# A change to a kernel

A Trainium2 kernel in raw Bass. Each change is traced through the code before it is run; then its result is given, and at the end why.

## The kernel

This version passes the check below. Parts that the changes do not touch are left out, as marked.

~~~python
import concourse.bass as bass
from concourse import mybir
from contextlib import ExitStack
B, D, H, HD = 4, 256, 16, 16
P = 128
G = D // P
TB = 128
CH = 32
NC = TB // CH
N = B * TB
KC = 4
HIST = KC - 1
E, EG, TOPG, TOPK, SCALING = 32, 4, 2, 8, 2.5
EI = 128
SHARED = 2
NS = 16
QB = 32
TILE = 256
EW = 2 * G * EI + D
F32, I32 = mybir.dt.float32, mybir.dt.int32
ALU, ACT, AX = mybir.AluOpType, mybir.ActivationFunctionType, mybir.AxisListType
STEP_MAGIC = 1.5 * 2.0 ** 20
TAKEN = -3.0e38
LOG_EXP = "natural_log_exp_and_others"
TILE_BANKS = {"T": (0,), "GU": (1, 2, 3), "YT": (4,)}
LAG = 2
class Ring:
    def __init__(self, full, empty):
        self.full, self.empty = full, empty
        self.used, self.place, self.turn = [0] * len(full), {}, {}
    def take(self, name, i, banks):
        turn = self.turn.get(banks, 0)
        bank = banks[turn % len(banks)]
        self.turn[banks] = turn + 1
        self.place[name, i] = bank, self.used[bank]
        self.used[bank] += 1
        return self.place[name, i]
    def filled(self, engine, name, i):
        bank, use = self.place[name, i]
        engine.wait_ge(self.full[bank], use + 1)
        return bank
    def emptied(self, engine, name, i):
        bank, use = self.place[name, i]
        engine.wait_ge(self.empty[bank], use + 1)
class Steps:
    def __init__(self, sem):
        self.sem, self.n = sem, 0
    def did(self, instruction):
        instruction.then_inc(self.sem, 1)
        self.n += 1
    def wait(self, engine, back=0):
        engine.wait_ge(self.sem, self.n - back)
def stages(j, NB):
    on = {s: j + ahead for s, ahead in (("A", 2), ("B", 1), ("C", 0), ("P", -1)) if 0 <= j + ahead < NB}
    if "P" in on and (on["P"] + 1) % (NB // 2) == 0:
        on["H"] = on["P"] // (NB // 2)
    return on
def network_kernel(nc, x, wproj, wo, wdelta, wb_state, wgate, wc_state, wshared, wexp, wquant, sel,
                   ident, heads, mean, drow, brow, gbrow, convw, onorm, alog, bdelta, lower, out):
    T = x.shape[1]
# ... lines 61 to 67 stand in the diff
    NQ = -(-NTH // P)
    ROWS = E * CAP + E * TILE
# ... lines 70 to 75 stand in the diff
            return ctx.enter_context(nc.sbuf_tensor(name, shape, dt))
        def sb1(name, shape, dt=F32):
            return first.enter_context(nc.sbuf_tensor(name, shape, dt))
        def sem(name):
            return ctx.enter_context(nc.semaphore(name))
        identity = sb("identity", [P, P])
        w_quant = sb("w_quant", [P, G, D])
        one_col = sb("one_col", [P, 1])
        zero_col = sb("zero_col", [P, 1])
        eps_col = sb("eps_col", [P, 1])
        eps5_col = sb("eps5_col", [P, 1])
        least_col = sb("least_col", [P, 1])
        less_col = sb("less_col", [P, 1])
# ... lines 89 to 95 stand in the diff
        ones_all = sb("ones_all", [P, P])
        macc = sb("macc", [P, NC + 1, E])
        ecap1 = sb("ecap1", [P, E])
        tile_no = sb("tile_no", [P, NQ])
        tab = sb("tab", [P, HALVES, P], I32)
        ztab = sb("ztab", [P, HALVES, E], I32)
        cnt = sb("cnt", [P, E])
        cnt_i = sb("cnt_i", [P, E], I32)
        ntile = sb("ntile", [P, E])
        t_incl = sb("t_incl", [P, E])
        cmp_t = sb("cmp_t", [P, NQ, E])
        mul_t = sb("mul_t", [P, NQ, E])
        tab_f = sb("tab_f", [P, 2, 4])
        zeros = sb("zeros", [P, 2 * D])
        w_delta = sb("w_delta", [P, G, D])
        w_bs = sb("w_bs", [P, G, 2 * NS])
        w_cs = sb("w_cs", [P, D])
        d_diag = sb("d_diag", [P, G, P])
        bias_row = sb("bias_row", [1, 2 * D])
        ones_mean = sb("ones_mean", [P, 2 * NS])
        b_delta = sb("b_delta", [P, G])
        qs = sb("qs", [P, NC * D // QB, 3])
        w_proj = sb1("w_proj", [P, G, 4, D])
        w_o = sb1("w_o", [P, G, D])
        w_gate = sb1("w_gate", [P, G, E])
        w_shared = sb1("w_shared", [P, SHARED, EW])
        ones_head = sb1("ones_head", [P, P])
        gbias_row = sb1("gbias_row", [P, E])
        conv_w = sb1("conv_w", [P, 3, G, KC])
        o_norm = sb1("o_norm", [P, 1])
        lower_tri = sb1("lower_tri", [P, EG, EG])
        eye = sb1("eye", [P, CH])
        caps = sb1("caps", [P, E])
        m_strict = sb1("m_strict", [P, CH])
        m_incl = sb1("m_incl", [P, CH])
        s_mask = sb1("s_mask", [P, 2 * HD])
        par = sb1("par", [P, 2])
        upto = sb1("upto", [P, P])
        before = sb1("before", [P, P])
        x_in = sb1("x_in", [P, NC, D])
        x_res = sb1("x_res", [P, NC, D])
        sq = sb1("sq", [P, 2 * G, N])
        xn = sq[:, 0:G, :].rearrange("p g (c d) -> p (g c) d", d=D)
        xT = sq[:, G:2 * G, :]
        raw = sb1("raw", [P, 3 * G, B, HIST + TB])
        conv = sb1("conv", [P, 3 * G, N])
        beta = sb1("beta", [P, G, N])
        nq = sb1("nq", [P, 2, 2, G, N])
        kne = sb1("kne", [P, 2, G, N])
        kt = sb1("kt", [P, 2, G, B, NC, 2 * HD])
        bv = sb1("bv", [P, 2, G, B, NC, 2 * HD])
        a_c = sb1("a_c", [P, CH, 2 * H])
        tu = sb1("tu", [P, 2, CH, CH])
        tmp = sb1("tmp", [P, 2 * 240])
        tt = sb1("tt", [P, 2, CH, 2 * H])
        pt = sb1("pt", [P, 2, NC, H, CH])
        r_sb = sb1("r_sb", [P, D])
        u_sb = sb1("u_sb", [P, D])
        s_sb = sb1("s_sb", [P, G, B, 2 * HD])
        o = sb1("o", [P, 2, G, NC, B, 2 * HD])
        sq_o = sb1("sq_o", [P, NC * D])
        oT = sb1("oT", [P, G, N])
        o_rs = sb1("o_rs", [P, NC * H])
        xn_r = sb1("xn_r", [P, NR, NC, D])
        xT1 = sb1("xT1", [P, G, N])
        h_s = sb1("h_s", [P, SHARED, N])
        stats, mv, std, off = ({ph: sb1(f"{name}_{ph}", [P, NC] + tail) for ph in ("pre", "route")}
                               for name, tail in (("stats", [6]), ("mv", [2]), ("std", []), ("off", [])))
        scores = sb1("scores", [P, NC, E])
        choice = sb1("choice", [P, NC, E])
        top_g = sb1("top_g", [P, NC, EG, 8])
        gsum = sb1("gsum", [P, NC, EG])
        cmp1 = sb1("cmp1", [P, NC, EG, EG])
        cmp2 = sb1("cmp2", [P, NC, EG, EG])
        gmask = sb1("gmask", [P, NC, EG])
        top8 = sb1("top8", [P, NC, 8])
        left = sb1("left", [P, NC, E])
        wsum = sb1("wsum", [P, NC])
        gw = sb1("gw", [P, NC, E])
        took = sb1("took", [P, NC, E])
        posv = sb1("posv", [P, NC, E])
        qa0, qb0, qc0 = kne[:, 0, 0, :], kne[:, 0, 1, :], kne[:, 1, 0, :]
        silu_s = sq_o[:, 0:N]
        oh1 = sq_o[:].rearrange("p (c k e) -> p c k e", c=NC, k=TOPK)
        first.close()
        NX, NW, NY, NX3, NH = 6, 6, 4, 4, 3
        SL = -(-(NTH + LAG - 30) // (HB - 2))
        xt = sb("xt", [P, NX, 2, D])
        wr = sb("wr", [P, NW, EW])
        xT2 = sb("xT2", [P, NH, G, TILE])
        sg2 = sb("sg2", [P, NH, TILE])
        h2 = sb("h2", [P, NH, TILE])
# ... lines 188 to 193 stand in the diff
        xa = sb("xa", [P, NC, D])
        xq = sb("xq", [P, NC, D])
        xT3 = sb("xT3", [P, G, N])
        sq3 = sb("sq3", [P, 2 * G, N])
        d_all = sb("d_all", [P, TB])
        d_a = sb("d_a", [P, TB])
        d_bx = sb("d_bx", [P, TB])
        hs = sb("hs", [P, TB])
        h_last = sb("h_last", [P, 1])
        qb = sb("qb", [P, NC * D])
        qc = sb("qc", [P, NC * D])
        quantT = sb("quantT", [P, G, N])
        for ph in ("tail", "quant"):
            for room, name, tail in ((stats, "stats", [6]), (mv, "mv", [2]), (std, "std", []), (off, "off", [])):
                room[ph] = sb(f"{name}_{ph}", [P, NC] + tail)
        ps = ctx.enter_context(nc.psum_tensor("ps", [P, 8, 512], F32))
        ST, AP, RU, QP = 3, 4, 6, 7
        s_const = sem("s_const")
        s_x = sem("s_x")
        s_xres = sem("s_xres")
        s_x1st = sem("s_x1st")
        s_xf = [sem(f"s_xf{n}") for n in range(8)]
        s_xe = [sem(f"s_xe{n}") for n in range(8)]
        ring = Ring(s_xf, s_xe)
        PHASES = ("pre", "route", "tail", "quant")
        s_var, s_ln, s_std, s_off, s_xn = ({ph: sem(f"{name}_{ph}") for ph in PHASES}
                                           for name in ("s_var", "s_ln", "s_std", "s_off", "s_xn"))
        s_init = sem("s_init")
        s_aneg = sem("s_aneg")
        s_ready = sem("s_ready")
        s_wqp = sem("s_wqp")
        s_wq = sem("s_wq")
        s_hist = sem("s_hist")
        s_conv = sem("s_conv")
        s_silu = sem("s_silu")
        s_sq = sem("s_sq")
        s_n2s = sem("s_n2s")
        s_nln = sem("s_nln")
        s_norm = sem("s_norm")
        s_kn = sem("s_kn")
        s_prod = sem("s_prod")
        s_kne = sem("s_kne")
        s_ap = sem("s_ap")
        s_apf = sem("s_apf")
        s_tt = sem("s_tt")
        s_r = sem("s_r")
        s_qs = sem("s_qs")
        s_kt = sem("s_kt")
        s_bv = sem("s_bv")
        s_oT = sem("s_oT")
        s_rev = sem("s_rev")
        s_tr = sem("s_tr")
        s_uev = sem("s_uev")
        s_ku = sem("s_ku")
        s_pu = sem("s_pu")
        s_sev = sem("s_sev")
        s_oev = sem("s_oev")
        s_osq = sem("s_osq")
        s_ored = sem("s_ored")
        s_oln = sem("s_oln")
        s_orn = sem("s_orn")
        s_on = sem("s_on")
        s_took = sem("s_took")
# ... lines 257 to 263 stand in the diff
        s_ztab = sem("s_ztab")
        s_zero = sem("s_zero")
        s_ends = [sem(f"s_ends{h}") for h in range(HALVES)]
        s_xt = [sem(f"s_xt{n}") for n in range(NX)]
        s_wr = [sem(f"s_wr{n}") for n in range(NW)]
        s_2s = sem("s_2s")
        s_ys = [sem(f"s_ys{n}") for n in range(NY)]
        s_x3 = [sem(f"s_x3{n}") for n in range(NX3)]
        s_yg = [sem(f"s_yg{n}") for n in range(2)]
        s_comb = sem("s_comb")
        s_spi = sem("s_spi")
        s_sp = sem("s_sp")
        s_da = sem("s_da")
        s_hs = sem("s_hs")
        s_store = sem("s_store")
        s_d3, s_dq = sem("s_d3"), sem("s_dq")
        constants = ((qa0.rearrange("p (o d) -> p o d", d=D), wquant), (identity[:], ident), (a_log[:], alog),
                     (o_norm[:], onorm), (w_proj[:], wproj), (conv_w[:], convw), (ones_head[:], heads),
                     (w_o[:], wo), (w_gate[:], wgate), (gbias_row[:], gbrow), (lower_tri[:], lower),
                     (w_shared[:], wshared), (w_delta[:], wdelta), (w_bs[:], wb_state),
                     (d_diag[:].rearrange("p k d -> p (k d)"), drow), (bias_row[:, 0:D], brow[0:1, :]),
                     (bias_row[:, D:2 * D], brow[0:1, :]),
                     (ones_mean[:], mean), (b_delta[:], bdelta))
        constants += tuple((w_cs[32 * b:32 * b + 32, :], wc_state[32 * b:32 * b + 32, b * D:(b + 1) * D])
# ... lines 288 to 294 stand in the diff
        def by_quadrant(dram, sbuf):
            for b in range(B):
                yield dram[b].rearrange("(c t) d -> t c d", t=CH), sbuf[quad(b)]
        @block.tensor
        def _(pe):
            pe.wait_ge(s_const, ALL_CONST)
            pe.wait_ge(s_ready, 1)
            for g in range(G):
                for n in range(G):
                    last = pe.transpose(ps[:, g, n * P:(n + 1) * P],
                                        qa0[:, n * D + g * P:n * D + (g + 1) * P], identity[:])
                last.then_inc(s_wqp, 1)
            pe.wait_ge(s_wq, 2)
            pe.matmul(ps[:, ST, 0:D], identity[:], zeros[:, 0:D], start=True, stop=True)
            def into(name, i):
                bank, use = ring.take(name, i, TILE_BANKS.get(name, banks))
                if use:
                    pe.wait_ge(s_xe[bank], use)
                return bank
            def done(last, bank):
                last.then_inc(s_xf[bank], 1)
            banks = (0, 1, 2)
            def turn_rows(name, i, src, *gs):
                for g in gs or range(G):
                    bank = into(f"{name}{g}", i)
                    for c in range(NC):
                        last = pe.transpose(ps[:, bank, c * P:(c + 1) * P], src[:, c, g * P:(g + 1) * P],
                                            identity[:])
                    done(last, bank)
            def pairs(i, c):
                pe.wait_ge(s_kne, 2 * (i + 1))
                pe.wait_ge(s_prod, i + 1)
                pe.wait_ge(s_apf, NC * i + c)
                for b in range(B):
                    for e in range(2):
                        for g in range(G):
                            at = slice(b * TB + c * CH, b * TB + (c + 1) * CH)
                            for q in range(4):
                                last = pe.matmul(ps[quad(q), AP + g, b * 128 + e * 64:b * 128 + e * 64 + 64],
                                                 kne[quad(q), e, g, at], nq[quad(q), i % 2, :, g, at],
                                                 start=True, stop=True)
                last.then_inc(s_ap, 1)
            def from_state(j, c):
                n = NC * j + c
                pe.wait_ge(s_prod, j + 1)
                pe.wait_ge(s_sev, n + 1)
                if n:
                    pe.wait_ge(s_uev, n)
                    pe.wait_ge(s_oev, n)
                for kind, bank in ((0, RU), (1, QP)):
                    for g in range(G):
                        for b in range(B):
                            for q in range(4):
                                last = pe.matmul(ps[quad(q), bank, 32 * (4 * g + b):32 * (4 * g + b) + 32],
                                                 nq[quad(q), j % 2, kind, g, b * TB + c * CH:b * TB + (c + 1) * CH],
                                                 s_sb[quad(q), g, b, :], start=kind == 0 or (g == 0 and b == 0),
                                                 stop=kind == 0, skip_group_check=kind == 1)
                    if kind == 0:
# ... lines 353 to 386 left out
            def input_turn(i, g):
                pe.wait_ge(s_xn["pre"], i + 1)
# ... lines 389 to 413 left out
            def route_turn(p, g):
                pe.wait_ge(s_xn["route"], p + 1)
                turn_rows("RT", p, xn_r[:, p % NR], g)
# ... lines 417 to 457 left out
            for j in range(-2, NB + 1):
                on = stages(j, NB)
                a, b_, p = on.get("A"), on.get("B"), on.get("P")
                A, Bs, C, Ps = a is not None, b_ is not None, "C" in on, p is not None
# ... lines 462 to 469 left out
                if Ps:
# ... lines 471 to 481 left out
                if Ps:
# ... lines 483 to 494 left out
                if Ps:
# ... lines 496 to 500 left out
                if Ps:
# ... lines 502 to 504 left out
                if Ps:
# ... lines 506 to 511 left out
                if Ps:
# ... lines 513 to 515 left out
                if Ps:
# ... lines 517 to 536 left out
                if Ps:
# ... lines 538 to 541 left out
                if Ps:
# ... lines 543 to 588 left out
            pe.wait_ge(s_tab, HALVES)
# ... lines 590 to 592 left out
            def delta_turns(i):
                pe.wait_ge(s_xn["tail"], i + 1)
# ... lines 595 to 622 left out
            def quant_turns(i):
                pe.wait_ge(s_xn["quant"], i + 1)
# ... lines 625 to 665 left out
            for i in range(NB):
                if i == HB - 2:
# ... lines 668 to 683 left out
                    slots(2)
                    deltas(i + 1)
                    slots(1)
                    inputs(i + 1)
                    slots(2)
                    means(i + 1)
                slots(SL - 15)
            quant_turns(NB - 1)
            quant_rows(NB - 1, 0, 1)
        @block.sync
        def _(sp):
            for dst, src in constants:
                sp.dma_start(dst, src).then_inc(s_const, 16)
            def load_x(i):
                if i:
                    sp.wait_ge(s_xn["pre"], i)
                for src, dst in by_quadrant(x[:, i * TB:(i + 1) * TB, :], x_in):
                    sp.dma_start(dst, src).then_inc(s_x, 16)
            def load_res(i):
                if i:
                    sp.wait_ge(s_x1, i)
                    sp.dma_start(x1s[i - 1], x_res[:].rearrange("p c d -> p (c d)")).then_inc(s_x1st, 16)
                    sp.wait_ge(s_x1st, 16 * i)
                if i < NB:
                    for src, dst in by_quadrant(x[:, i * TB:(i + 1) * TB, :], x_res):
                        sp.dma_start(dst, src).then_inc(s_xres, 16)
            load_x(0)
            load_x(1)
            load_res(0)
            sp.wait_ge(s_init, 1)
            for h in range(HALVES):
                for n in range(E):
                    sp.dma_start(xs[h][E * CAP + n * TILE:E * CAP + (n + 1) * TILE, :]
                                 .rearrange("(p r) d -> p (r d)", r=2), zeros[:]).then_inc(s_zero, 16)
            def clear_end(h, e):
                sp.wait_ge(s_ztab, h + 1)
                at = sp.value_load(ztab[0:1, h, e:e + 1], min_val=0, max_val=ROWS - TILE)
                sp.dma_start(xs[h][bass.ds(at, TILE), :].rearrange("(p r) d -> p (r d)", r=2), zeros[:])\
                    .then_inc(s_ends[h], 16)
            load_x(2)
            load_x(3)
            for j in range(1, NB + 1):
                if j + 3 < NB:
                    load_x(j + 3)
                load_res(j)
                if j == HB + 1:
                    for e in range(E):
                        clear_end(0, e)
# ... lines 732 to 738 stand in the diff
                if t >= NX:
                    ring.filled(sp, "T", t - NX)
                sp.dma_start(xt[:, t % NX].rearrange("p r d -> p (r d)"),
                             xs[h][bass.ds(at, TILE), :].rearrange("(p r) d -> p (r d)", r=2))\
                    .then_inc(s_xt[t % NX], 16)
                q = 4 + n // P
                e = sp.value_load(tab[q:q + 1, h, n % P:n % P + 1], min_val=0, max_val=E - 1)
                if t >= NW:
                    ring.filled(sp, "YT", t - NW)
                sp.dma_start(wr[:, t % NW, :], wexp[bass.ds(e, 1), :, :].rearrange("o p w -> p (o w)"))\
                    .then_inc(s_wr[t % NW], 16)
# ... lines 750 to 772 stand in the diff
                h = i // HB
                if i % HB == 0:
                    for n in range(NY):
                        pool.wait_ge(s_ys[n], 16 * (-(-(NTH * (h + 1) - n) // NY)))
                for c in range(NC):
                    n = NC * i + c
                    if n >= NG:
                        pool.wait_ge(s_comb, n - NG + 1)
                    for k in range(TOPK):
                        if fetched >= 2:
                            pool.wait_ge(s_yg[fetched % 2], 16 * (fetched // 2))
                        nc.gpsimd.indirect_dma_start(
                            yg[:, n % NG, k, :], None,
                            ys[h][:, :], bass.IndirectOffsetOnAxis(idx_y[:, i, c, k:k + 1], 0))\
                            .then_inc(s_yg[fetched % 2], 16)
                        fetched += 1
        @block.scalar
        def _(act):
            CONV_ORDER = (2, 3, 0, 1, 4, 5)
            def root(ph, i):
                nc.scalar.preload_act_table_set(LOG_EXP)
                act.wait_ge(s_var[ph], NC * (i + 1))
                nc.scalar.activation(std[ph][:], mv[ph][:, :, 1], ACT.Ln, bias=eps5_col[:]).then_inc(s_ln[ph], 1)
                act.wait_ge(s_ln[ph], i + 1)
                nc.scalar.activation(std[ph][:], std[ph][:], ACT.Exp, scale=-0.5).then_inc(s_std[ph], 1)
            def rows(ph, i, dst, src):
                act.wait_ge(s_off[ph], i + 1)
                for c in range(NC):
                    last = nc.scalar.activation(dst[:, c, :], src[:, c, :], ACT.Identity, bias=off[ph][:, c:c + 1],
                                                scale=std[ph][:, c:c + 1])
                last.then_inc(s_xn[ph], 1)
            def input_rows(i):
# ... lines 805 to 813 stand in the diff
                rows("tail", i, xa, x3[:, i % NX3])
            def empty(name, i, dst, func=ACT.Copy, **more):
                bank = ring.filled(act, name, i)
                src = ps[:, bank, :]
                if len(dst.shape) == 3:
                    src = src.rearrange("p (c d) -> p c d", c=dst.shape[1])
                nc.scalar.activation(dst, src, func, **more).then_inc(s_xe[bank], 1)
            act.wait_ge(s_const, ALL_CONST)
            nc.scalar.activation(a_neg[:], a_log[:], ACT.Exp).then_inc(s_aneg, 1)
            for g in range(G):
                act.wait_ge(s_wqp, g + 1)
                nc.scalar.activation(w_quant[:, g, :], ps[:, g, 0:D], ACT.Copy).then_inc(s_wq, 1)
            def key_halves(i):
                act.wait_ge(s_kn, i + 1)
                if i:
                    act.wait_ge(s_ap, NC * i)
                for e in range(2):
                    nc.scalar.activation(kne[:, e], conv[:, G:2 * G, :], ACT.Copy, scale=par[:, e:e + 1])\
                        .then_inc(s_kne, 1)
            def new_rows(j, c):
                n = NC * j + c
                act.wait_ge(s_pu, n + 1)
                if j >= 2:
                    act.wait_ge(s_oT, j - 1)
                nc.scalar.activation(o[:, j % 2, :, c].rearrange("p g b m -> p g (b m)"),
                                     ps[:, QP, 0:D].rearrange("p (g n) -> p g n", g=G), ACT.Copy).then_inc(s_oev, 1)
            def new_values(j, c):
                n = NC * j + c
                act.wait_ge(s_tr, n + 1)
                if n:
                    act.wait_ge(s_pu, n)
                    act.wait_ge(s_ku, n)
                nc.scalar.activation(u_sb[:], ps[:, RU, D:2 * D], ACT.Copy).then_inc(s_uev, 1)
            def history(i):
                nc.scalar.activation(raw[:, :, :, 0:HIST], raw[:, :, :, TB:TB + HIST], ACT.Copy).then_inc(s_hist, 1)
                act.wait_ge(s_hist, i + 1)
            def raws(i, *ns):
                for n in ns:
                    bank = ring.filled(act, f"PROJ{n}", i)
                    if i:
                        act.wait_ge(s_bv, i)
                    by_chunk = ps[:, bank, :].rearrange("p (c b t) -> p b c t", c=NC, b=B)
                    nc.scalar.activation(conv[:, n, :].rearrange("p (b c t) -> p b c t", b=B, c=NC), by_chunk,
                                         ACT.Copy, scale=conv_w[:, n // G, n % G, HIST:])
                    nc.scalar.activation(raw[:, n, :, HIST:].rearrange("p b (c t) -> p b c t", c=NC), by_chunk,
                                         ACT.Copy).then_inc(s_xe[bank], 1)
            def betas(i, *gs):
                act.wait_ge(s_prod, i)
                for g in gs:
# ... lines 863 to 884 left out
                                         bias=least_col[:]).then_inc(s_nln, 1)
                for n in range(2):
                    act.wait_ge(s_nln, 2 * i + n + 1)
                    nc.scalar.activation(sq[:, G * n:G * n + G, :], sq[:, G * n:G * n + G, :], ACT.Exp,
                                         scale=-0.5).then_inc(s_norm, 1)
            def squares(p):
                act.wait_ge(s_oev, NC * (p + 1))
                if p:
                    act.wait_ge(s_idx, p)
                nc.scalar.activation(sq_o[:], o[:, p % 2].rearrange("p g c b m -> p (g c b m)"), ACT.Square).then_inc(s_osq, 1)
            def inverses(p):
                nc.scalar.preload_act_table_set(LOG_EXP)
                act.wait_ge(s_ored, p + 1)
                nc.scalar.activation(o_rs[:], o_rs[:], ACT.Ln, bias=eps_col[:], scale=1.0 / HD).then_inc(s_oln, 1)
                act.wait_ge(s_oln, p + 1)
                nc.scalar.activation(o_rs[:], o_rs[:], ACT.Exp, scale=-0.5).then_inc(s_orn, 1)
            def halves(name, i, dst, *gs):
                for g in gs or range(G):
                    empty(f"{name}{g}", i, dst[:, g, :])
            def sigmoids(p):
                bank = ring.filled(act, "LG", p)
                nc.scalar.activation(scores[:], ps[:, bank, 0:NC * E].rearrange("p (c e) -> p c e", c=NC),
                                     ACT.Sigmoid).then_inc(s_xe[bank], 1)
            def gate(p, n):
                if n:
                    ring.emptied(act, f"SU{n - 1}", p)
                empty(f"SG{n}", p, silu_s, ACT.Silu)
            act.wait_ge(s_ready, 1)
            for j in range(-2, NB + 1):
                on = stages(j, NB)
                a, b_, p = on.get("A"), on.get("B"), on.get("P")
                A, Bs, C, Ps = a is not None, b_ is not None, "C" in on, p is not None
                if Bs:
                    key_halves(b_)
                if Ps:
                    squares(p)
                    inverses(p)
                if A:
                    root("pre", a)
                if C:
                    new_values(j, 0)
                if A:
                    input_rows(a)
                if Ps:
                    root("route", p)
                if A:
                    halves("XT", a, xT, 1)
                    halves("XT", a, xT, 0)
                if Ps:
# ... lines 934 to 939 stand in the diff
                    history(a)
                    raws(a, 3)
                    raws(a, 2)
                    raws(a, 0)
                if Ps:
                    halves("RT", p, xT1, 0)
                if A:
                    raws(a, 5)
                    raws(a, 1)
                if C:
                    new_values(j, 1)
                if Ps:
                    gate(p, 0)
                if A:
                    betas(a, 1)
                if C:
                    new_rows(j, 1)
                if A:
                    silus(a, 0)
                    raws(a, 4)
                if Ps:
                    gate(p, 1)
                    sigmoids(p)
                if A:
                    silus(a, 1)
                if C:
                    new_values(j, 2)
                if A:
                    betas(a, 0)
                if C:
                    new_rows(j, 2)
                if A:
                    silus(a, 2)
                    silus(a, 3)
                    raised(a, 0)
                    raised(a, 1)
                    silus(a, 4)
                    raised(a, 3)
                if C:
                    new_values(j, 3)
                if A:
                    raised(a, 2)
                    norms(a)
                    silus(a, 5)
                if C:
                    new_rows(j, 3)
            def tile_in(t):
                if t >= NH:
# ... lines 988 to 1077 left out
            for i in range(NB):
                if i == HB - 2:
# ... lines 1080 to 1104 left out
        def _(dve):
# ... lines 1106 to 1125 left out
            def quantize(qa, qb, qc, n, st, between=None):
# ... lines 1127 to 1130 left out
                st.did(V.tensor_scalar(qb.bitcast(I32), qa.bitcast(I32), 0x7FFFFFFF, None, ALU.bitwise_and))
# ... lines 1132 to 1144 left out
                st.did(V.tensor_scalar(qc.bitcast(I32), qb.bitcast(I32), 0x7F800000, None, ALU.bitwise_and))
# ... lines 1146 to 1276 left out
            def solve(j0, j1):
                for j in range(j0, j1):
                    rows = CH - 1 - j
                    part = tmp[:, 0:2 * rows * j].rearrange("p (s i k) -> p s i k", s=2, k=j)
                    sT.wait(dve)
                    sT.did(V.tensor_tensor(part, tu[:, :, j + 1:, j:j + 1].broadcast_to([P, 2, rows, j]),
                                           tu[:, :, j:j + 1, 0:j].broadcast_to([P, 2, rows, j]), ALU.mult))
# ... lines 1284 to 1310 left out
            def head_norm(p):
                dve.wait_ge(s_orn, p + 1)
                flat = o[:, p % 2].rearrange("p g c b m -> p (g c b m)")
                rows = flat.rearrange("p (n d) -> p n d", d=HD)
                V.tensor_tensor(rows, rows, o_rs[:].unsqueeze(2).broadcast_to([P, NC * H, HD]), ALU.mult)\
# ... lines 1316 to 1320 left out
            def residual(p):
# ... lines 1322 to 1328 left out
                norm_stats(x_res, "route", sP)
            def route_rows(p):
                offsets("route", p)
# ... lines 1332 to 1349 left out
                st.did(V.tensor_tensor(cmp2[:], cmp2[:], lower_tri[:].unsqueeze(1).broadcast_to([P, NC, EG, EG]),
                                       ALU.mult))
                st.wait(dve)
                st.did(V.tensor_tensor(cmp1[:], cmp1[:], cmp2[:], ALU.add))
                st.wait(dve)
                st.did(V.tensor_reduce(gmask[:], cmp1[:], AX.X, ALU.add))
                st.wait(dve)
                st.did(V.tensor_scalar(gmask[:], gmask[:], float(TOPG), None, ALU.is_lt))
                st.wait(dve)
                grouped = choice[:].rearrange("p c (g s) -> p (c g) s", s=S)
                st.did(V.tensor_tensor(grouped, grouped, gmask[:].rearrange("p c g -> p (c g)").unsqueeze(2)
                                       .broadcast_to([P, NC * EG, S]), ALU.mult))
                st.wait(dve)
                st.did(V.tensor_scalar(choice[:], choice[:], 0.0, None, ALU.add))
                st.wait(dve)
                for c in range(NC):
                    st.did(V.max(top8[:, c, :], choice[:, c, :]))
                for c in range(NC):
                    st.wait(dve, NC - 1)
                    st.did(V.match_replace(left[:, c, :], top8[:, c, :], choice[:, c, :], TAKEN))
                st.wait(dve)
                st.did(V.tensor_scalar(took[:], left[:], TAKEN, None, ALU.is_equal))
                if p:
                    st.did(V.tensor_copy(macc[:, 0, :], macc[:, NC, :]))
                st.wait(dve)
                for c in range(NC):
                    last = V.tensor_tensor(macc[:, c + 1, :], macc[:, c, :], took[:, c, :], ALU.add)
                    if c < NC - 1:
                        st.did(last)
                        st.wait(dve)
                last.then_inc(s_took, 1)
                st.did(V.tensor_tensor(gw[:], took[:], scores[:], ALU.mult))
                st.wait(dve)
                st.did(V.tensor_reduce(wsum[:], gw[:], AX.X, ALU.add))
                st.wait(dve)
                st.did(V.tensor_scalar(wsum[:], wsum[:], 1e-20, None, ALU.add))
                st.wait(dve)
                st.did(V.reciprocal(wsum[:], wsum[:]))
                st.wait(dve)
                st.did(V.scalar_tensor_tensor(gw[:], gw[:], SCALING, wsum[:].unsqueeze(2).broadcast_to([P, NC, E]),
                                              ALU.mult, ALU.mult))
            def positions(p):
                st = sP
                bank = ring.filled(dve, "RK", p)
                V.tensor_tensor(posv[:], ps[:, bank, 0:NC * E].rearrange("p (c e) -> p c e", c=NC),
                                ecap1[:].unsqueeze(1).broadcast_to([P, NC, E]), ALU.add).then_inc(s_xe[bank], 1)
                ring.emptied(dve, "RK", p)
                st.did(V.tensor_tensor(posv[:], posv[:], took[:], ALU.mult))
                st.wait(dve)
# ... lines 1399 to 1405 stand in the diff
                st.did(V.tensor_tensor(oh1, oh1, gw[:].unsqueeze(2).broadcast_to([P, NC, TOPK, E]), ALU.mult))
                st.wait(dve)
                V.tensor_reduce(wsel[:, p], oh1, AX.X, ALU.add).then_inc(s_idx, 1)
            def gated(p, n):
                ring.emptied(dve, f"SG{n}", p)
                bank = ring.filled(dve, f"SU{n}", p)
                V.tensor_tensor(h_s[:, n, :], silu_s, ps[:, bank, :], ALU.mult).then_inc(s_xe[bank], 1)
            def shared_rows(p):
                dve.wait_ge(s_xn["route"], p + 1)
                row = x_res[:].rearrange("p (m two) d -> p m (two d)", two=2)
                for m in range(2):
                    bank = ring.filled(dve, f"SD{m}", p)
                    V.tensor_tensor(row[:, m], row[:, m], ps[:, bank, :], ALU.add).then_inc(s_xe[bank], 1)
                ring.emptied(dve, "SD0", p)
                ring.emptied(dve, "SD1", p)
                dve.sem_inc(s_x1, 1)
            def tables(h):
                st = sP
                bank = ring.filled(dve, "CN", h)
                V.tensor_copy(cnt[:], ps[:, bank, 0:E]).then_inc(s_xe[bank], 1)
                st.did(V.memset(macc[:, NC, :], 0.0))
                ring.emptied(dve, "CN", h)
                V.scalar_tensor_tensor(ztab[:, h], cnt[:], -1.0, ecap1[:], ALU.add, ALU.add).then_inc(s_ztab, 1)
                st.did(V.tensor_scalar(cnt_i[:], cnt[:], float(TILE - 1), None, ALU.add))
                st.wait(dve)
                st.did(V.tensor_scalar(cnt_i[:], cnt_i[:], 8, None, ALU.logical_shift_right))
                st.wait(dve)
                st.did(V.tensor_copy(ntile[:], cnt_i[:]))
                st.did(V.memset(steps_y[:, h, 0:1], 0.0))
                st.wait(dve, 1)
                st.did(V.tensor_scalar(steps_y[:, h, 1:], ntile[:, 0:E - 1], float(TILE), -float(CAP),
                                       ALU.mult, ALU.add))
                st.did(V.tensor_tensor_scan(t_incl[:], ones_all[:, 0:E], ntile[:], zero_col[:], ALU.mult, ALU.add))
                st.wait(dve)
                upto = t_incl[:].unsqueeze(1).broadcast_to([P, NQ, E])
                st.did(V.tensor_tensor(cmp_t[:], upto, tile_no[:].unsqueeze(2).broadcast_to([P, NQ, E]), ALU.is_le))
                st.wait(dve)
                st.did(V.tensor_reduce(tab_f[:, 1, 0:NQ], cmp_t[:], AX.X, ALU.add))
                st.did(V.tensor_tensor(mul_t[:], cmp_t[:], upto, ALU.mult))
                st.wait(dve)
                st.did(V.tensor_reduce(tab_f[:, 0, 0:NQ], mul_t[:], AX.X, ALU.max))
                st.wait(dve)
                st.did(V.tensor_tensor(tab_f[:, 0, 0:NQ], tile_no[:], tab_f[:, 0, 0:NQ], ALU.subtract))
                st.wait(dve)
                st.did(V.tensor_scalar(tab_f[:, 0, 0:NQ], tab_f[:, 0, 0:NQ], float(TILE), None, ALU.mult))
                st.wait(dve)
                st.did(V.scalar_tensor_tensor(tab_f[:, 0, 0:NQ], tab_f[:, 1, 0:NQ], float(CAP), tab_f[:, 0, 0:NQ],
                                              ALU.mult, ALU.add))
                st.wait(dve)
# ... lines 1455 to 1458 left out
                dve.sem_inc(s_tab, 1)
            for j in range(-2, NB + 1):
                on = stages(j, NB)
                a, b_, p = on.get("A"), on.get("B"), on.get("P")
                A, Bs, C, Ps = a is not None, b_ is not None, "C" in on, p is not None
                if C:
                    right_side(j, 0)
                if Ps:
# ... lines 1467 to 1469 left out
                if Ps:
# ... lines 1471 to 1477 left out
                if Ps:
# ... lines 1479 to 1483 left out
                if Ps:
# ... lines 1485 to 1502 left out
                if Ps:
# ... lines 1504 to 1512 left out
                if Ps:
# ... lines 1514 to 1518 left out
                if Ps:
# ... lines 1520 to 1525 left out
                if Ps:
# ... lines 1527 to 1533 left out
                if Ps:
# ... lines 1535 to 1540 left out
            def rows_of_y(p):
                h = p // HB
                st = s3
                shape = [P, NC, TOPK, E]
                st.did(V.tensor_tensor(oh2[:], pos8[:, p].unsqueeze(3).broadcast_to(shape),
# ... lines 1546 to 1552 left out
                V.scalar_tensor_tensor(idx_y[:, p], sum2[:], -1.0, pos8[:, p], ALU.add, ALU.add)\
# ... lines 1554 to 1573 left out
            def combine(i, c, k0=0, k1=TOPK):
                n = NC * i + c
                for way in range(2):
                    dve.wait_ge(s_yg[way], 16 * TOPK // 2 * (n + 1))
# ... lines 1578 to 1580 left out
                for k in range(k0, k1):
# ... lines 1582 to 1585 left out
                    if k < TOPK - 1:
                        s3.did(last)
                if k1 == TOPK:
                    last.then_inc(s_comb, 1)
            def combine_between(i, c):
                combine(i, c, 0, TOPK // 2)
                slots(1)
                combine(i, c, TOPK // 2)
# ... lines 1594 to 1619 left out
            def quant_rows(i):
# ... lines 1621 to 1625 left out
                quantize(xq[:].rearrange("p c d -> p (c d)"), qb[:], qc[:], NC * D // QB, sQ, slots)\
                    .then_inc(s_xn["quant"], 1)
# ... lines 1628 to 1638 left out
            for i in range(NB):
                if i == HB - 2:
# ... lines 1641 to 1662 left out
                if i < HB - 2:
                    slots(SL - 21)
            add("QO", NB - 1)
def kernel(**inputs):
# ... lines 1667 to 1682 left out
    def rows(v):
        return np.ascontiguousarray(np.broadcast_to(v, (P,) + v.shape))
    arrays = {
# ... lines 1686 to 1704 left out
        "drow": rows(a["L1_attn_D"]),
        "brow": rows(a["L1_ffn_bias"]),
        "gbrow": rows(a["L0_ffn_gate_bias"]),
# ... lines 1708 to 1712 left out
        "lower": rows(np.tril(np.ones((EG, EG), np.float32), -1)),
    }
    nc = bacc.Bacc("TRN2", target_bir_lowering=False, num_devices=1)
    aps = {n: nc.dram_tensor(f"in_{n}", v.shape, mybir.dt.from_np(v.dtype), kind="ExternalInput").ap()
           for n, v in arrays.items()}
    out = nc.dram_tensor("out", a["L0_attn_x"].shape, F32, kind="ExternalOutput").ap()
# ... lines 1719 to 1721 left out
~~~

## The check

Each version is built for the chip and then run in the instruction-level simulator with its race detector on. The run must end, and the outputs must be finite and agree with the reference within bounds. A version can fail by a data race, a semaphore race, a deadlock, NaN or inf, wrong values, a read of memory that it has not written, or a refusal by the build. The simulator fills memory that was never written with NaN and refuses most reads of bytes that still belong to an earlier tile.

## Change 1, to the kernel above

~~~diff
--- before.py
+++ after.py
@@ -61,7 +61,7 @@
     NB = T // TB
     HALVES = 2
     HB = NB // HALVES
-    NR = 3
+    NR = 2
     CAP = B * T // HALVES + TILE
     NTH = B * T // HALVES * TOPK // TILE + E - 1
     NT = HALVES * NTH
@@ -70,6 +70,7 @@
     xs = [nc.dram_tensor(f"scr_xs{h}", [ROWS, D], F32, kind="Internal").ap() for h in range(HALVES)]
     ys = [nc.dram_tensor(f"scr_ys{h}", [NTH * TILE, D], F32, kind="Internal").ap() for h in range(HALVES)]
     x1s = nc.dram_tensor("scr_x1", [NB, P, NC * D], F32, kind="Internal").ap()
+    xns = nc.dram_tensor("scr_xn", [NB - HB, P, NC * D], F32, kind="Internal").ap()
     with ExitStack() as ctx:
         first = ctx.enter_context(ExitStack())
         def sb(name, shape, dt=F32):
@@ -89,7 +90,7 @@
         a_neg = sb("a_neg", [P, 1])
         a_log = sb("a_log", [P, 1])
         wsel = sb("wsel", [P, NB, NC, TOPK])
-        idx = sb("idx", [P, NR, NC, TOPK], I32)
+        idx = sb("idx", [P, NB, NC, TOPK], I32)
         idx_y = sb("idx_y", [P, NB, NC, TOPK], I32)
         pos8 = sb("pos8", [P, NB, NC, TOPK])
         steps_y = sb("steps_y", [P, HALVES, E])
@@ -188,6 +189,7 @@
         y2 = sb("y2", [P, NY, 2, D])
         oh2 = sb("oh2", [P, NC, TOPK, E])
         sum2 = sb("sum2", [P, NC, TOPK])
+        late = sb("late", [P, 2, NC, D])
         NG = 6
         yg = sb("yg", [P, NG, TOPK, D])
         x3 = sb("x3", [P, NX3, NC, D])
@@ -257,7 +259,9 @@
         s_idx = sem("s_idx")
         s_idx_y = sem("s_idx_y")
         s_x1 = sem("s_x1")
-        s_scat = sem("s_scat")
+        s_scat = [sem(f"s_scat{n}") for n in range(2)]
+        s_xr = [sem(f"s_xr{n}") for n in range(2)]
+        s_late = [sem(f"s_late{n}") for n in range(2)]
         s_dA, s_dB, s_dP, s_dT = (sem(f"s_d{n}") for n in "ABPT")
         s_tabf = sem("s_tabf")
         s_tab = sem("s_tab")
@@ -288,7 +292,7 @@
                            for b in range(B))
         ALL_CONST = 16 * len(constants)
         CHUNKS = NC * NB
-        SENT = 16 * NC * TOPK
+        SENT = 16 * NC * TOPK // 2
         block = ctx.enter_context(nc.Block())
         def quad(b):
             return slice(32 * b, 32 * b + 32)
@@ -732,7 +736,8 @@
             sp.wait_ge(s_tab, HALVES)
             sp.wait_ge(s_zero, 16 * HALVES * E)
             sp.wait_ge(s_ends[0], 16 * E)
-            sp.wait_ge(s_scat, SENT * HB)
+            for way in range(2):
+                sp.wait_ge(s_scat[way], SENT * HB)
             def load_tile(t):
                 h, n = t // NTH, t % NTH
                 at = sp.value_load(tab[n // P:n // P + 1, h, n % P:n % P + 1], min_val=0, max_val=ROWS - TILE)
@@ -750,23 +755,42 @@
             for t in range(NT):
                 if t == NTH:
                     sp.wait_ge(s_ends[1], 16 * E)
-                    sp.wait_ge(s_scat, SENT * NB)
+                    for way in range(2):
+                        sp.wait_ge(s_scat[way], SENT * NB)
                 load_tile(t)
                 if t % 4 == 3 and t < 4 * E:
                     clear_end(1, t // 4)
             sp.wait_ge(s_store, 64 * NB)
         @block.gpsimd
         def _(pool):
-            for i in range(NB):
-                pool.wait_ge(s_idx, i + 1)
+            def scatter(i, rows, under_way):
                 for c in range(NC):
                     for k in range(TOPK):
-                        sent = (NC * i + c) * TOPK + k
-                        if sent:
-                            pool.wait_ge(s_scat, 16 * sent)
+                        n = (NC * i + c) * TOPK + k
+                        landed = n - under_way
+                        if landed >= 0:
+                            pool.wait_ge(s_scat[landed % 2], 16 * (landed // 2 + 1))
                         nc.gpsimd.indirect_dma_start(
-                            xs[i // HB][:, :], bass.IndirectOffsetOnAxis(idx[:, i % NR, c, k:k + 1], 0),
-                            xn_r[:, i % NR, c, :], None).then_inc(s_scat, 16)
+                            xs[i // HB][:, :], bass.IndirectOffsetOnAxis(idx[:, i, c, k:k + 1], 0),
+                            rows[:, c, :], None).then_inc(s_scat[n % 2], 16)
+            def load_rows(i):
+                nc.gpsimd.dma_start(late[:, i % 2].rearrange("p c d -> p (c d)"), xns[i - HB])\
+                    .then_inc(s_late[i % 2], 16)
+            for i in range(HB):
+                pool.wait_ge(s_idx, i + 1)
+                scatter(i, xn_r[:, i % NR], 1)
+            pool.wait_ge(s_idx, NB)
+            pool.wait_ge(s_tab, HALVES)
+            for way in range(2):
+                pool.wait_ge(s_xr[way], 16 * (NB - HB) // 2)
+            load_rows(HB)
+            for i in range(HB, NB):
+                for way in range(2):
+                    pool.wait_ge(s_scat[way], SENT * i)
+                if i + 1 < NB:
+                    load_rows(i + 1)
+                pool.wait_ge(s_late[i % 2], 16 * ((i - HB) // 2 + 1))
+                scatter(i, late[:, i % 2], 2)
             pool.wait_ge(s_idx_y, NB)
             fetched = 0
             for i in range(NB):
@@ -805,9 +829,15 @@
                 act.wait_ge(s_prod, i)
                 rows("pre", i, xn, x_in)
             def route_rows(p):
-                if p >= NR:
-                    act.wait_ge(s_scat, SENT * (p - NR + 1))
+                if NR <= p < HB + NR:
+                    for way in range(2):
+                        act.wait_ge(s_scat[way], SENT * (p - NR + 1))
+                elif p >= NR:
+                    act.wait_ge(s_xr[p % 2], 16 * ((p - NR - HB) // 2 + 1))
                 rows("route", p, xn_r[:, p % NR], x_res)
+            def keep_rows(p):
+                act.wait_ge(s_xn["route"], p + 1)
+                act.dma_start(xns[p - HB], xn_r[:, p % NR].rearrange("p c d -> p (c d)")).then_inc(s_xr[p % 2], 16)
             def tail_rows(i):
                 if i:
                     ring.filled(act, "XT31", i - 1)
@@ -934,6 +964,8 @@
                     route_rows(p)
                 if C:
                     new_rows(j, 0)
+                if Ps and p >= HB:
+                    keep_rows(p)
                 if Ps:
                     halves("RT", p, xT1, 1)
                 if A:
@@ -1399,7 +1431,7 @@
                 for c in range(NC):
                     st.did(V.max(pos8[:, p, c, :], posv[:, c, :]))
                 st.wait(dve)
-                st.did(V.tensor_scalar(idx[:, p % NR], pos8[:, p], -1.0, None, ALU.add))
+                st.did(V.tensor_scalar(idx[:, p], pos8[:, p], -1.0, None, ALU.add))
                 st.did(V.tensor_tensor(oh1, posv[:].unsqueeze(2).broadcast_to([P, NC, TOPK, E]),
                                        pos8[:, p].unsqueeze(3).broadcast_to([P, NC, TOPK, E]), ALU.is_equal))
                 st.wait(dve)
~~~

### Trace

1. The hunks in order.
   - `NR` goes 3→2, so `xn_r` has two slots.
   - DRAM `xns` [NB-HB, P, NC*D] is added.
   - `idx` gets `NB` entries instead of `NR`.
   - `late` [P, 2, NC, D] is placed after `sum2`.
   - `s_scat` becomes two semaphores, and `s_xr` and `s_late` are two each.
   - `SENT` is halved.
   - SP waits both `s_scat` ways, at `HB` and at `NB`.
   - Pool scatters the first half from `xn_r` with one under way, then reloads `xns` into `late` and scatters with two under way.
   - ACT `route_rows` has new waits, and `keep_rows` stores to `xns`.
   - ACT calls `keep_rows` after `new_rows(j, 0)`.
   - DVE writes `idx[:, p]`.

2. Sizes. T is not printed. NTH = 16*HB + 31 and `SL = ceil((NTH - 28)/(HB - 2))`; `slots(SL - 21)` needs SL >= 21. HB=8 gives 131/6 → 22, while HB=16 gives 259/14 → 19, a negative count. So HB=8, NB=16 (T=2048) is the natural reading, and it is used below. The one expression that needs an even `NB - HB` is `16 * (NB - HB) // 2`; with 8 blocks it is 64, four stores per way. An odd HB would break it: HB=9 would ask 72 of each way, while one way gets only four stores, or 64. That needs T=2304, an unlikely size.

3. Scatter counts. One block sends 4*8 = 32 DMAs, 16 per way, hence 256 increments = `SENT`. First half: n=0 has landed=-1 and no wait. n=1 waits `s_scat[0]`>=16. n=2 waits `s_scat[1]`>=16. n=255 waits way 0 at 16*(254//2+1)=2048, and the last completion brings way 1 to 2048 = SENT*8. Second half: n=256 waits landed=254, way 0 >= 2048. n=257 waits way 1 >= 2048. n=258 waits way 0 >= 2064, which only n=256 can supply. n=511 waits way 1 for 509: 16*255=4080. The end value is 4096 per way = SENT*16, as SP waits.

4. Can increments of two DMAs mix on one semaphore? The Trainium skill's DMA page warns that two DMAs in flight on one semaphore can pass a wait early. With two under way, n and n+1 use different parities, and n+2 waits for n. With one under way, n waits n-1, which itself waited n-2. Each way has at most one in flight, so this closes as safe.

5. `xn_r` reuse with two slots. ACT at p=2 waits both ways at 256: block 0 landed. At p=8: 7*256, block 6. At p=9 (the last p < HB+NR=10): 2048, block 7. At p=10: `s_xr[0]`>=16, the store of block 8. p=11: `s_xr[1]`>=16, block 9. p=12: `s_xr[0]`>=32, block 10. p=15: `s_xr[1]`>=48; the stores on way 1 are 9, 11, 13, and 13 is the third. Every wait names block p-2. PE also reads slot p-2 for the `RT` transposes; ACT evacuated those through `halves("RT", ...)` in the earlier iteration, after `ring.filled`, so its own later write follows them.

6. Does the shorter ring cause a cycle? Block p-2's scatter needs `s_idx`>=p-1, from DVE `positions(p-2)`, two iterations behind ACT's `route_rows(p)`. `squares(p)` already waits `s_idx`>=p. The extra scatter wait points only backwards. For p>=10 the wait is on ACT's own earlier DMA, issued two iterations before, and that DMA waits for `s_xn["route"]`, which `rows` incremented. No cycle.

7. `keep_rows(p)`: `act.wait_ge(s_xn["route"], p + 1)` holds before the DMA is issued, so the rows are written. Store p on a way follows a waited p-2, so `s_xr` also has one in flight per way. The DMA goes SBUF to DRAM from ACT with no cast, and both sides are [128, 1024] F32. Legal.

8. Pool reload. It waits `s_xr[way]`>=64, so all eight stores have landed and every row of `xns` it will read is written. `load_rows(8)` writes `late[0]`. i=8: both scatter ways at 2048, `load_rows(9)` into `late[1]`, wait `s_late[0]`>=16. i=9: ways >= 2304, so block 8 has finished reading `late[0]`, then `load_rows(10)` into it; wait `s_late[1]`>=16. i=10: `s_late[0]`>=32. i=15: no load, `s_late[1]`>=64, the fourth load on that way. Each slot's readers finish before the overwrite.

9. `late` is allocated after `first.close()`, so it shares bytes with phase one. Offsets, in stack order: xt 12288, wr 18432, xT2 6144, sg2 3072, h2 3072, y2 8192, oh2 4096, sum2 128 → `late` begins at 55424 and ends at 63616. In phase one, the weights and masks end near 19116, `x_in` at 23212, `x_res` at 27308, `sq` at 35500, `raw` at 48076, `conv` at 60364, `beta` at 64460. So `late` covers `conv` and `beta`. Is either still in use? They serve stages A and B, which end before C's last trip at j=NB-1; block NB-1's P stage at j=NB needs C's results through `s_oev`. Pool waits `s_idx` NB and `s_tab` 2, both after that chain. `x_res`, whose last store may still be running, lies elsewhere.

10. Buffers moved 8 KiB up: `yg` now 63616–112768, `x3` to 129152, and `qb`, `qc`, `quantT` reach about 163972, with the small tail stats after. `xn_r` begins near 163916. Could a tail write hit a pending `xn_r` read? Pool's gathers feed the tail, and they follow all scatters and the `s_xr` waits. The moved `x3` falls on `tu`, `tmp`, `tt`, `pt`, B- and C-side buffers that are dead by then; its loads are in left-out lines and start, as far as printed, after phase one.

11. Space. Phase one dominates (about 185 KB against 164 KB), and it shrinks by 4096. Persistent `idx` grows from 384 to 2048, +1664. The peak falls by 2432 bytes. Five new semaphores are small against the 256 on the core, of which some are reserved.

12. Two scatters to `xs[1]` at once: do rows coincide? `posv` is `ecap1` plus a rank per expert, masked by `took`; `max` picks the eight selected positions of each token. Different tokens of one expert have different ranks, and different experts lie `CAP` apart. Rows are unique within a DMA and between DMAs. `clear_end(1, e)` starts at e*CAP+cnt, beyond all ranks, and TILE rows still fit because CAP = 4096+256. A detector that charged the whole of `xs` to every scatter would object to the new pair. It would also object to scatters beside the unordered `clear_end` stores to `xs`, which already have no wait from Pool, so the accounting must be by actual rows.

13. SP reads. Tiles of half 0 wait both ways at 2048; t=NTH waits 4096 and `s_ends[1]`. Pool's second half needs only `s_tab`, `s_idx` and `s_xr`, none produced by SP's tile loop, so SP cannot starve it. `clear_end(1, 31)` is issued at t=127 < NTH=159.

14. DVE writes `idx[:, p]` once per block, and Pool reads the same index after `s_idx`>=p+1 (or NB). No overwrite remains.

15. Weighing. No certain fault was found. The riskiest new access is Pool's write of `late` over `conv`/`beta`, closed by `pool.wait_ge(s_tab, HALVES)`. Next is the pair of open scatters, closed by distinct rows. The remaining risk is a coarser race rule for indirect writes, or an unseen user of the moved buffers. The forecast is a pass.

Verdict before the run: it passes the check (chance of passing: 85 in 100).

### Result

The version passed the check. It also gave the right result on a Trainium2 chip.

## Why change 1 passed

A near version failed with a semaphore race:

~~~text
SemaphoreRace: Pool (I-40363) waits for semaphore $183 s_late >= 16, which can be met by Pool (I-40358) (incremented it to 16) and also by Pool (I-40361) (incremented it to 32): on hardware the wait may pass after either.
~~~

From that version to this one:

~~~diff
--- before.py
+++ after.py
@@ -262,5 +262,5 @@
         s_scat = [sem(f"s_scat{n}") for n in range(2)]
         s_xr = [sem(f"s_xr{n}") for n in range(2)]
-        s_late = sem("s_late")
+        s_late = [sem(f"s_late{n}") for n in range(2)]
         s_dA, s_dB, s_dP, s_dT = (sem(f"s_d{n}") for n in "ABPT")
         s_tabf = sem("s_tabf")
@@ -775,5 +775,6 @@
                             rows[:, c, :], None).then_inc(s_scat[n % 2], 16)
             def load_rows(i):
-                nc.gpsimd.dma_start(late[:, i % 2].rearrange("p c d -> p (c d)"), xns[i - HB]).then_inc(s_late, 16)
+                nc.gpsimd.dma_start(late[:, i % 2].rearrange("p c d -> p (c d)"), xns[i - HB])\
+                    .then_inc(s_late[i % 2], 16)
             for i in range(HB):
                 pool.wait_ge(s_idx, i + 1)
@@ -789,5 +790,5 @@
                 if i + 1 < NB:
                     load_rows(i + 1)
-                pool.wait_ge(s_late, 16 * (i - HB + 1))
+                pool.wait_ge(s_late[i % 2], 16 * ((i - HB) // 2 + 1))
                 scatter(i, late[:, i % 2], 2)
             pool.wait_ge(s_idx_y, NB)
~~~

The most fragile place is the double-buffered reload. `load_rows(i + 1)` is issued before Pool waits for block i, so two loads into `late` can be open together. What keeps it right is `.then_inc(s_late[i % 2], 16)` with `pool.wait_ge(s_late[i % 2], 16 * ((i - HB) // 2 + 1))`.

With one way per slot, the load of block i + 2 is issued only after the scatters of block i have landed. Those scatters followed the wait for load i, so each way has one load open.

The near version had a single `s_late`. Its first wait, `>= 16`, was the Pool wait I-40363, which either I-40358 (to 16) or I-40361 (to 32) could meet. These are likely `load_rows(HB)` and `load_rows(HB + 1)`. The message states the rule: the wait may pass after either increment.

The Trainium skill's DMA page gives the physical ground. A load's increments arrive engine by engine, and two DMAs in flight on one semaphore can fill a count before the earlier one has landed. The scatter could then send stale rows of `late`. The near version on a chip: not run.

The same parity split keeps the two open scatters apart on `s_scat[n % 2]`. `pool.wait_ge(s_scat[way], SENT * i)` protects the slot before it is refilled.

The trace in hindsight. Step 8 decided it by walking `late` and both `s_late` ways to 16, 32 and 64. It never said why one semaphore would fail; steps 4 and 7 made that argument only for `s_scat` and `s_xr`.

Step 13 is false in "needs only `s_tab`, `s_idx` and `s_xr`": Pool's second half also waits on `s_scat` and `s_late`. Both are raised by Pool's own DMAs, so its conclusion stands.

Step 8 holds on recounting, given the inferred HB=8. Step 12's distinct rows rest on left-out setup of `ecap1` and the ranks, and step 10 on left-out `x3` loads. The pass settles in the simulator that neither these accesses nor a coarser race rule made it fail; the chip run gave the right result.

To carry over. When a change issues the next DMA load before waiting for the current one, check for each wait on a completion semaphore that every load it does not count is ordered after the wait or after the increments it counts. A semaphore for each slot, as here, is one way to get this.
